# Attention-output transposes moved from the tensor engine to fp16 DMA transposes, with new staging buffers, schedule and FFN bank choice

A Trainium2 kernel in raw Bass, reviewed for correctness before it was run.

## The reference

~~~python
import numpy as np
import jax
import jax.numpy as jnp
def _softmax(x, axis=-1):
    return jax.nn.softmax(x, axis=axis)
def _gelu(x):
    return jax.nn.gelu(x, approximate=True)
def _silu(x):
    return jax.nn.silu(x)
def _sigmoid(x):
    return jax.nn.sigmoid(x)
def _layernorm(x, axis=-1, eps=1e-05):
    m = jnp.mean(x, axis=axis, keepdims=True)
    v = jnp.var(x, axis=axis, keepdims=True)
    return (x - m) / jnp.sqrt(v + eps)
def _scatter_add(tgt, idx, src, axis=0):
    return tgt.at[idx].add(src)
def _segment_sum(src, seg, n):
    return jax.ops.segment_sum(src, seg, n)
kernel_name = 'mk_seq_preln_d1_jaxref_r8_a942a0'
def setup_inputs(seed: int=0):
    np.random.seed(seed)
    _w = jnp.asarray
    def _L0_attn_setup():
        import jax, jax.numpy as jnp
        import numpy as np
        HEAD_SIZE = 64
        key = jax.random.key(seed)
        ks = jax.random.split(key, 5)
        B, N, D, H, E, O = (2, 256, 128, 16, HEAD_SIZE, 128)
        return {'query': jax.random.normal(ks[0], (B, N, D), dtype=jnp.float32), 'Wq': jax.random.normal(ks[1], (H, D, E), dtype=jnp.float32) / np.sqrt(D), 'Wk': jax.random.normal(ks[2], (H, D, E), dtype=jnp.float32) / np.sqrt(D), 'Wv': jax.random.normal(ks[3], (H, D, E), dtype=jnp.float32) / np.sqrt(D), 'Wp': jax.random.normal(ks[4], (H * E, O), dtype=jnp.float32) / np.sqrt(H * E), 'bp': jnp.zeros((O,), dtype=jnp.float32)}
    _L0_attn_in = _L0_attn_setup()
    def _L0_ffn_setup():
        import jax, jax.numpy as jnp
        import numpy as np
        LN_EPS = 1e-05
        def layer_norm(x, g, b):
            mu = jnp.mean(x, axis=-1, keepdims=True)
            var = jnp.mean(jnp.square(x - mu), axis=-1, keepdims=True)
            return (x - mu) * jax.lax.rsqrt(var + LN_EPS) * g + b
        def ternary_quant(w):
            scale = 1.0 / jnp.clip(jnp.mean(jnp.abs(w)), 1e-05)
            wq = jnp.clip(jnp.round(w * scale), -1.0, 1.0) / scale
            return w + jax.lax.stop_gradient(wq - w)
        key = jax.random.key(seed)
        ks = jax.random.split(key, 3)
        dim, hidden = (128, 512)
        B, S = (8, 128)
        x = jax.random.normal(ks[0], (B, S, dim), dtype=jnp.float32)
        w1 = jax.random.normal(ks[1], (hidden, dim), dtype=jnp.float32) * 0.02
        w2 = jax.random.normal(ks[2], (dim, hidden), dtype=jnp.float32) * 0.02
        return {'x': x, 'ln1_g': jnp.ones((dim,), jnp.float32), 'ln1_b': jnp.zeros((dim,), jnp.float32), 'w1': w1, 'b1': jnp.zeros((hidden,), jnp.float32), 'ln2_g': jnp.ones((hidden,), jnp.float32), 'ln2_b': jnp.zeros((hidden,), jnp.float32), 'w2': w2, 'b2': jnp.zeros((dim,), jnp.float32)}
    _L0_ffn_in = _L0_ffn_setup()
    _d = {'L0_attn_query': _L0_attn_in['query'], 'L0_attn_Wq': _L0_attn_in['Wq'], 'L0_attn_Wk': _L0_attn_in['Wk'], 'L0_attn_Wv': _L0_attn_in['Wv'], 'L0_attn_Wp': _L0_attn_in['Wp'], 'L0_attn_bp': _L0_attn_in['bp'], 'L0_ffn_ln1_g': _L0_ffn_in['ln1_g'], 'L0_ffn_ln1_b': _L0_ffn_in['ln1_b'], 'L0_ffn_w1': _L0_ffn_in['w1'], 'L0_ffn_b1': _L0_ffn_in['b1'], 'L0_ffn_ln2_g': _L0_ffn_in['ln2_g'], 'L0_ffn_ln2_b': _L0_ffn_in['ln2_b'], 'L0_ffn_w2': _L0_ffn_in['w2'], 'L0_ffn_b2': _L0_ffn_in['b2']}
    _x0 = _d['L0_attn_query']
    _d['L0_attn_query'] = jax.random.normal(jax.random.fold_in(jax.random.key(seed), 1), (32, 256, 128), dtype=_x0.dtype)
    del _x0
    return _d
def reference(L0_attn_query, L0_attn_Wq, L0_attn_Wk, L0_attn_Wv, L0_attn_Wp, L0_attn_bp, L0_ffn_ln1_g, L0_ffn_ln1_b, L0_ffn_w1, L0_ffn_b1, L0_ffn_ln2_g, L0_ffn_ln2_b, L0_ffn_w2, L0_ffn_b2):
    def _L0_attn_ref(query, Wq, Wk, Wv, Wp, bp):
        import jax, jax.numpy as jnp
        import numpy as np
        HEAD_SIZE = 64
        B, N, D = query.shape
        H, _, E = Wq.shape
        scale = 1.0 / jnp.sqrt(jnp.asarray(E, query.dtype))
        q = jnp.einsum('bnd,hde->bhne', query, Wq) * scale
        k = jnp.einsum('bmd,hde->bhme', query, Wk)
        v = jnp.einsum('bmd,hde->bhme', query, Wv)
        logits = jnp.einsum('bhne,bhme->bhnm', q, k)
        attn = jax.nn.softmax(logits, axis=-1)
        out = jnp.einsum('bhnm,bhme->bnhe', attn, v)
        out = jnp.swapaxes(out, -1, -2).reshape(B, N, E * H)
        return jnp.dot(out, Wp) + bp
    def _L0_ffn_ref(x, ln1_g, ln1_b, w1, b1, ln2_g, ln2_b, w2, b2):
        import jax, jax.numpy as jnp
        import numpy as np
        LN_EPS = 1e-05
        def layer_norm(x, g, b):
            mu = jnp.mean(x, axis=-1, keepdims=True)
            var = jnp.mean(jnp.square(x - mu), axis=-1, keepdims=True)
            return (x - mu) * jax.lax.rsqrt(var + LN_EPS) * g + b
        def ternary_quant(w):
            scale = 1.0 / jnp.clip(jnp.mean(jnp.abs(w)), 1e-05)
            wq = jnp.clip(jnp.round(w * scale), -1.0, 1.0) / scale
            return w + jax.lax.stop_gradient(wq - w)
        h = layer_norm(x, ln1_g, ln1_b)
        h = jnp.einsum('bsd,hd->bsh', h, ternary_quant(w1)) + b1
        h = jax.nn.gelu(h, approximate=False)
        h = layer_norm(h, ln2_g, ln2_b)
        out = jnp.einsum('bsh,dh->bsd', h, ternary_quant(w2)) + b2
        return out
    x = L0_attn_query
    x = x + _L0_attn_ref(_layernorm(x, axis=-1), L0_attn_Wq, L0_attn_Wk, L0_attn_Wv, L0_attn_Wp, L0_attn_bp)
    x = x + _L0_ffn_ref(_layernorm(x, axis=-1), L0_ffn_ln1_g, L0_ffn_ln1_b, L0_ffn_w1, L0_ffn_b1, L0_ffn_ln2_g, L0_ffn_ln2_b, L0_ffn_w2, L0_ffn_b2)
    return x
_drawn_inputs = setup_inputs
def setup_inputs(seed=0):
    import zlib
    import numpy as np
    out = dict(_drawn_inputs(seed))
    spreads = {'L0_attn_bp': (0.0, 0.1),
     'L0_ffn_ln1_g': (1.0, 0.2),
     'L0_ffn_ln1_b': (0.0, 0.312),
     'L0_ffn_b1': (0.0, 0.1),
     'L0_ffn_ln2_g': (1.0, 0.2),
     'L0_ffn_ln2_b': (0.0, 0.294),
     'L0_ffn_b2': (0.0, 0.1)}
    factors = {}
    for name, (base, spread) in spreads.items():
        noise = np.random.default_rng([zlib.crc32(name.encode()), seed]).standard_normal(out[name].shape)
        drawn = base * np.exp(spread * noise) if base else spread * noise
        out[name] = jnp.asarray(drawn.astype(out[name].dtype))
    for name, factor in factors.items():
        out[name] = (out[name] * factor).astype(out[name].dtype)
    return out
~~~

## The kernel before

This version passed the check below.

Parts that the change does not touch are left out, as marked.

~~~python
from contextlib import ExitStack
import concourse.bass as bass
import numpy as np
from concourse import mybir
F32, F16 = mybir.dt.float32, mybir.dt.float16
ALU, ACT, AX = mybir.AluOpType, mybir.ActivationFunctionType, mybir.AxisListType
ROP = bass.bass_isa.ReduceOp
B, N, D = 32, 256, 128
H, E = 16, 64
F = 512
P = 128
NB = N // P
NT = B * NB
HC = H * E // P
FC = F // P
NH = B * H
EPS = 1e-5
TINY = 1e-20
VW = 130
GH = 4
Q_LEAD, MAX_LEAD, PV_LAG = 22, 19, 3
FFN_LEAD = 2
TAIL = 8
P_RING = 4
VALUE_STEPS = (3, 7, 11, 15)
FIRST_VALUE_STEPS = (-3, -2, 2, 6)
PIECE_STEPS = (0, 4, 6, 14)
XT_RING = 3
class Signal:
    def __init__(self, sem, step=1):
        self.sem, self.step, self.count, self.at = sem, step, 0, {}
class Queues:
    def __init__(self):
        self.of = {name: [] for name in ("sp", "act", "pool", "dve", "pe")}
        self.waited = {}
    def do(self, engine, fn, signal=None, key=None):
        if signal is None:
            self.of[engine].append(fn)
            return
        signal.count += signal.step
        signal.at[key] = signal.count
        self.of[engine].append(lambda e: fn(e).then_inc(signal.sem, signal.step))
    def wait(self, engine, signal, key):
        value = signal.at[key]
        if self.waited.get((engine, signal.sem), 0) >= value:
            return
        self.waited[engine, signal.sem] = value
        self.of[engine].append(lambda e: e.wait_ge(signal.sem, value))
    def replay(self, engine, e):
        for fn in self.of[engine]:
            fn(e)
def layer(nc, x_in, wq_in, wk_in, wv_in, wp_in, bp_in, g1_in, lb1_in, w1_in, b1_in,
          g2_in, lb2_in, w2_in, b2_in, out):
    ctx = ExitStack()
    with ctx:
        def sb(name, shape, dt=F32):
            return ctx.enter_context(nc.sbuf_tensor(name, shape, dt))
        def signal(name, step=1):
            return Signal(ctx.enter_context(nc.semaphore(name)), step)
        q = Queues()
        do, wait = q.do, q.wait
        bank = [ctx.enter_context(nc.psum_tensor(f"bank{i}", [P, 512], F32)) for i in range(8)]
        X = sb("X", [P, NT, D])
        ident = sb("ident", [P, P])
        Mh, Ml = sb("Mh", [P, H, D], F16), sb("Ml", [P, H, D], F16)
        Wvh, Wvl = sb("Wvh", [P, H * E], F16), sb("Wvl", [P, H * E], F16)
        Wph, Wpl = sb("Wph", [P, HC, D], F16), sb("Wpl", [P, HC, D], F16)
        T1h, T1l = sb("T1h", [P, F], F16), sb("T1l", [P, F], F16)
        T2h, T2l = sb("T2h", [P, FC, D], F16), sb("T2l", [P, FC, D], F16)
        bias2 = sb("bias2", [P, D])
        bp_all = sb("bp_all", [P, D])
        largest = sb("largest", [P, 20])
        s_exp = sb("s_exp", [P, H])
        s_y, s_f1, s_f2 = sb("s_y", [P, 1]), sb("s_f1", [P, 1]), sb("s_f2", [P, 1])
        half = sb("half", [P, 2])
        xn = sb("xn", [P, NB, D])
        xTh = [sb(f"xTh{i}", [P, N], F16) for i in range(XT_RING)]
        xTl = [sb(f"xTl{i}", [P, N], F16) for i in range(XT_RING)]
        Qh = [sb(f"Qh{i}", [P, H, N], F16) for i in range(2)]
        Ql = [sb(f"Ql{i}", [P, H, N], F16) for i in range(2)]
        negmax = [sb(f"negmax{i}", [P, P]) for i in range(2)]
        shift = [sb(f"shift{i}", [H * NB, P], F16) for i in range(2)]
        V = [sb(f"V{i}", [P, NB, H, VW], F16) for i in range(2)]
        p32 = [sb(f"p32_{i}", [P, NB, N]) for i in range(P_RING)]
        ph = [sb(f"ph{i}", [P, NB, N], F16) for i in range(P_RING)]
        pl = [sb(f"pl{i}", [P, NB, N], F16) for i in range(P_RING)]
        o_part = [sb(f"o_part{i}", [P, NB, E]) for i in range(2)]
        O = [sb(f"O{i}", [P, NB, H, E]) for i in range(2)]
        rsum = [sb(f"rsum{i}", [P, NB, H]) for i in range(2)]
        OTh, OTl = sb("OTh", [P, HC, N], F16), sb("OTl", [P, HC, N], F16)
        st0, mv0 = sb("st0", [P, NB, 6]), sb("mv0", [P, NB, 2])
        ve0, r0 = sb("ve0", [P, NB]), sb("r0", [P, NB])
        st1, mv1 = sb("st1", [P, NB, 6]), sb("mv1", [P, NT, 2])
        ve1, r1 = sb("ve1", [P, NT]), sb("r1", [P, NT])
        setup = ExitStack()
        def tmp(name, shape, dt=F32):
            return setup.enter_context(nc.sbuf_tensor(name, shape, dt))
        W = tmp("W", [P, 3, H * E])
        Wv_last = tmp("Wv_last", [P, H * E])
        WT = O[1][:, :, :, :].rearrange("p t h e -> p (t h e)").rearrange("p (i c d) -> p i c d", i=2, c=HC)
        M32 = O[0][:, :, :, :].rearrange("p t h e -> p (t h e)").rearrange("p (h d) -> p h d", h=H)
        Wp = tmp("Wp", [P, HC, D])
        w1, w2 = tmp("w1", [P, FC, D]), tmp("w2", [P, F])
        g1, lb1, g2, lb2 = tmp("g1", [P, 1]), tmp("lb1", [P, 1]), tmp("g2", [P, FC]), tmp("lb2", [P, FC])
        b1_all, b2_all = tmp("b1_all", [P, F]), tmp("b2_all", [P, D])
        ones = tmp("ones", [P, P])
        part = tmp("part", [P, 20])
        psums, sums = tmp("psums", [P, 2]), tmp("sums", [P, 2])
# ... lines 109 to 120 left out
        x_tok = x_in.rearrange("b (t p) d -> p (b t) d", p=P)
        def load(dst, src, sig, key, **kw):
            do("sp", lambda e: e.dma_start(dst, src, **kw), sig, key)
        def load_w(i, src, sig):
            load(W[:, i, :].rearrange("p (h e) -> p h e", h=H), src.rearrange("h d e -> d h e"), sig, "w")
        def load_x(c):
            tl = slice(NB * edges[c], NB * edges[c + 1])
            load(X[:, tl, :], x_tok[:, tl, :], x_loaded[c], "x")
        load_w(0, wq_in, qk_loaded)
# ... lines 130 to 134 left out
        load_x(1)
        wp_v = wp_in.rearrange("(e c hh) o -> hh e c o", c=HC, hh=2)
        for hh in range(2):
            load(Wp[hh * E:(hh + 1) * E, :, :], wp_v[hh], wp_loaded, "wp")
# ... lines 139 to 148 left out
        s_const, s_id = signal("s_const"), signal("s_ident")
        do("pool", lambda e: e.memset(ident[:, :], 0.0), s_id, "zero")
        do("pool", lambda e: e.memset(half[:, :], -0.5), s_const, "half")
        wait("pool", s_id, "zero")
        do("pool", lambda e: e.affine_select(out=ident[:, :], in_=ident[:, :], compare_op=ALU.not_equal, fill=1.0,
                                             base=0, pattern=[[-1, P]], channel_multiplier=1), s_id, "ident")
        s_dc = signal("s_dve_const")
        for i in range(2):
# ... lines 157 to 171 left out
        def settled(engine):
            if n_step[0]:
                wait(engine, s_w, n_step[0])
        def largest_of(dst, src, key):
            do("dve", lambda e: e.tensor_reduce(dst, src, AX.X, ALU.max, apply_absolute_value=True), s_w, key)
        def over_partitions(cols, key):
            wait("pool", s_w, key)
            do("pool", lambda e: e.partition_all_reduce(largest[:, cols], part[:, cols], P, ROP.max), s_all, key)
        def inverses(cols, key):
            wait("dve", s_all, key)
            step(lambda e: e.tensor_scalar(largest[:, cols], largest[:, cols], TINY, None, ALU.max))
            step(lambda e: e.reciprocal(inv[:, cols], largest[:, cols]))
        def high(src32, hi, key, scale=1.0):
            settled("act")
            if isinstance(scale, float):
                do("act", lambda e: e.activation(hi, src32, ACT.Copy), s_hi, key)
            else:
                do("act", lambda e: e.activation(hi, src32, ACT.Identity, scale=scale), s_hi, key)
        def low(src32, hi, lo, key, scale=None):
            wait("dve", s_hi, key)
            settled("dve")
# ... lines 193 to 196 left out
        t_banks, m_banks = {(0, 0): bank[0], (0, 1): bank[1], (1, 0): bank[2], (1, 1): bank[4]}, bank[5:7] + bank[0:2]
        wait("pe", s_id, "ident")
        wait("pe", qk_loaded, "w")
        for j in range(2):
# ... lines 201 to 306 left out
        def shared_product(stationary, moving, key, fn):
# ... lines 308 to 311 left out
            def out():
                wait("dve", s_fb, key)
                step(lambda e: fn(e, m), key)
            later.append(out)
        def less_last_row():
            shared_product(last, T1, "T1_last", lambda e, m: e.tensor_tensor(T1[:, :], T1[:, :], m[:, :], ALU.subtract))
        def bias1_product():
            step(lambda e: e.tensor_scalar(lbrep1[:, :], ones[:, :], lb1[:, :], None, ALU.mult))
# ... lines 320 to 322 left out
        def bias1_row():
            step(lambda e: e.scalar_tensor_tensor(T1[:, :], b1_all[:, :], ident[:, D - 1:D], T1[:, :], ALU.mult, ALU.add))
        def t1_largest():
            settled("dve")
            largest_of(part[:, 18:19], T1[:, :], "part_t1")
            over_partitions(slice(18, 19), "part_t1")
        def t1_split():
            inverses(slice(18, 19), "part_t1")
            step(lambda e: e.tensor_tensor(s_f1[:, :], rsc[:, 0:1], largest[:, 18:19], ALU.mult))
            high(T1[:, :], T1h[:, :], "T1", inv[:, 18:19])
            later.append(lambda: low(T1[:, :], T1h[:, :], T1l[:, :], "T1", inv[:, 18:19]))
        def gains2():
            settled("dve")
            for c in range(FC):
                fn = (lambda e, c=c: e.tensor_scalar(above[1][:, c * D:(c + 1) * D], tern[1][:, c * D:(c + 1) * D],
                                                     gs2[:, c:c + 1], None, ALU.mult))
                step(fn) if c == FC - 1 else do("dve", fn)
            hi, lo = (T[:, :, :].rearrange("p c d -> p (c d)") for T in (T2h, T2l))
            high(above[1][:, :], hi, "T2")
            later.append(lambda: low(above[1][:, :], hi, lo, "T2"))
        def bias2_product():
            settled("dve")
            for c in range(FC):
                fn = lambda e, c=c: e.tensor_scalar(lbrep2[:, c, :], ones[:, :], lb2[:, c:c + 1], None, ALU.mult)
                step(fn) if c == FC - 1 else do("dve", fn)
            m = misc_take()
            settled("pe")
            for c in range(FC):
# ... lines 351 to 353 left out
            def add():
                wait("dve", s_fb, 1)
                do("dve", lambda e: e.scalar_tensor_tensor(bias2[:, :], m[:, 0:D], rsc[:, 1:2], b2_all[:, :],
                                                           ALU.mult, ALU.add), s_w, "ffn_weights")
            later.append(add)
        pieces = [sum_w1, sum_w2, w_scales, f_scales, lambda: ternary(0), lambda: ternary_out(0), lambda: ternary(1),
                  lambda: ternary_out(1), gains1, less_last_row, bias1_product, bias1_row, t1_largest, t1_split,
                  gains2, bias2_product]
        work_at = {(b, s): [] for b in range(-2, B + 1) for s in range(H)}
        for n, fn in enumerate(pieces):
            work_at[1 + n // len(PIECE_STEPS), PIECE_STEPS[n % len(PIECE_STEPS)]].append(fn)
        for t, fn in ((-22, lambda: m_scaled(1)), (-20, lambda: m_low(1)), (-15, v_largest), (-12, v_split),
                      (8, p_largest), (12, p_high), (18, p_low)):
            work_at[divmod(t, H)].append(fn)
        s_st, s_r0, s_xn, s_xbp = signal("s_ln_stats"), signal("s_ln_root"), signal("s_xn"), signal("s_x_plus_bp")
        s_misc = signal("s_misc_ready")
        s_mhi, s_mlo = signal("s_misc_hi"), signal("s_misc_lo")
        s_q, s_qhi, s_qlo = signal("s_q"), signal("s_q_hi"), signal("s_q_lo")
        s_q32, s_qlp = signal("s_q_copied"), signal("s_q_lo_pool")
        s_ms, s_mx = signal("s_max_scores"), signal("s_max")
        s_sh = [signal(f"s_shift{i}", 16) for i in range(2)]
        s_sc, s_exp_done, s_ph, s_pl = signal("s_scores"), signal("s_exp"), signal("s_p_hi"), signal("s_p_lo")
        s_pv, s_o1, s_o, s_on = signal("s_pv"), signal("s_o_part"), signal("s_o"), signal("s_o_normal")
        s_x1 = signal("s_x1_stats")
        sc_bank, pv_bank, misc_banks = bank[0:2], bank[4:6], (bank[3], bank[7])
        ms_bank = lambda g: bank[5] if g < MAX_LEAD and g % 2 else bank[2]
        q_bank = lambda g: bank[4] if g < Q_LEAD and g // 2 % 2 else bank[6]
        early = lambda g: g < Q_LEAD
        q_low_of = lambda g: s_qlp if early(g) else s_qlo
        q_read_of = lambda g: s_q32 if early(g) else s_qlo
        q_copy = lambda g: p32[g // 2 % P_RING]
        ms_last, q_last = {}, {}
        misc_reader, misc_turn = [None, None], [0]
        def misc_take():
            misc_turn[0] ^= 1
            if misc_reader[misc_turn[0]]:
                wait("pe", *misc_reader[misc_turn[0]])
            return misc_banks[misc_turn[0]]
        def misc_read(sig, key):
            misc_reader[misc_turn[0]] = (sig, key)
        later = []
        def norm_stats(b):
            wait("dve", x_of[b], "x")
# ... lines 397 to 411 left out
        def norm_apply(b):
            wait("dve", s_r0, b)
            wait("dve", s_st, ("mv", b))
            if b:
                wait("dve", s_misc, ("xT", b - 1))
            for t in range(NB):
                do("dve", lambda e, t=t: e.tensor_scalar(xn[:, t, 0:D - 1], X[:, NB * b + t, 0:D - 1], mv0[:, t, 0:1],
                                                         r0[:, t:t + 1], ALU.subtract, ALU.mult), s_xn, b)
        def add_bp(b):
            wait("pool", s_xn, b)
            wait("pool", bp_loaded, "bp")
            tiles = X[:, NB * b:NB * b + NB, :]
            do("pool", lambda e: e.tensor_tensor(tiles, tiles, bp_all[:, :].unsqueeze(1).to_broadcast([P, NB, D]), ALU.add),
               s_xbp, b)
        def low_part(lo, src, hi, key):
            def fn():
                wait("dve", s_mhi, key)
                do("dve", lambda e: e.tensor_tensor(lo, src, hi, ALU.subtract), s_mlo, key)
            misc_read(s_mlo, key)
            later.append(fn)
        def x_transposed(b):
            r = b % XT_RING
            misc = misc_take()
            wait("pe", s_xn, b)
            wait("pe", s_dc, "consts")
            for t in range(NB):
                do("pe", lambda e, t=t: e.transpose(misc[:, t * P:(t + 1) * P], xn[:, t, :], ident[:, :]),
                   *((s_misc, ("xT", b)) if t == NB - 1 else ()))
            wait("act", s_misc, ("xT", b))
            if b >= XT_RING:
                wait("act", s_sc, H * (b - XT_RING) + H - 1)
            do("act", lambda e: e.activation(xTh[r][:, :], misc[:, 0:N], ACT.Copy), s_mhi, ("xT", b))
            low_part(xTl[r][:, :], misc[:, 0:N], xTh[r][:, :], ("xT", b))
        def queries(g):
            b, h, r = g // H, g % H, (g // H) % XT_RING
            wait("pe", s_mlo, ("xT", b))
            wait("pe", s_w, ("M", h // 8))
            dst = q_bank(g)
# ... lines 450 to 488 left out
        def max_out(g):
            b, h = g // H, g % H
            wait("dve", s_ms, g)
            if b >= 2:
                wait("dve", s_misc, ("shift", b - 2))
            do("dve", lambda e: e.tensor_reduce(negmax[b % 2][:, NB * h:NB * h + NB],
                                                ms_bank(g)[:, :].rearrange("p (t m) -> p t m", t=NB),
                                                AX.X, ALU.max, negate=True), s_mx, g)
        def shift_rows(b):
# ... lines 498 to 501 left out
            def out_and_over():
                wait("dve", s_misc, ("shift", b))
                if b >= 2:
                    wait("dve", s_sh[b % 2], b - 2)
                do("dve", lambda e: e.tensor_copy(shift[b % 2][:, :], misc[0:H * NB, 0:P]), s_mlo, ("shift", b))
                wait("sp", s_mlo, ("shift", b))
                wait("sp", q_low_of(H * b + H - 2), H * b + H - 2)
                do("sp", lambda e: e.dma_start(Qh[b % 2][D - 1:D, :, :].rearrange("p h (t n) -> p (h t) n", t=NB),
                                               shift[b % 2][:, :]), s_sh[b % 2], b)
            later.append(out_and_over)
        def scores(g):
# ... lines 513 to 517 left out
            for t in range(NB):
                o = sc_bank[g % 2][:, t * N:(t + 1) * N]
                for n, (xt, qq) in enumerate(((xTh, Qh), (xTh, Ql), (xTl, Qh))):
                    do("pe", lambda e, o=o, xt=xt, qq=qq, t=t, n=n: e.matmul(
                        o, xt[r][:, t * P:(t + 1) * P], qq[b % 2][:, h, :], start=n == 0, stop=n == 2),
# ... lines 523 to 533 left out
        def split_p(g):
            i = g % P_RING
            wait("act", s_exp_done, g)
            if g >= P_RING:
                wait("act", s_pv, g - P_RING)
                wait("pool", s_pv, g - P_RING)
            do("act", lambda e: e.activation(ph[i][:, :, :], p32[i][:, :, :], ACT.Copy), s_ph, g)
            wait("pool", s_ph, g)
            do("pool", lambda e: e.tensor_tensor(pl[i][:, :, :], p32[i][:, :, :], ph[i][:, :, :], ALU.subtract), s_pl, g)
        def values(b, m, half_):
            r, cols = b % XT_RING, slice(half_ * 512, half_ * 512 + 512)
            h0 = half_ * 8
            misc = misc_take()
            wait("pe", s_mlo, ("xT", b))
            wait("pe", s_all, "Wv")
            for n, (xt, w) in enumerate(((xTh, Wvh), (xTh, Wvl), (xTl, Wvh))):
                do("pe", lambda e, xt=xt, w=w, n=n: e.matmul(misc[:, :], xt[r][:, m * P:(m + 1) * P], w[:, cols],
                                                             start=n == 0, stop=n == 2),
                   *((s_misc, ("V", b, m, half_)) if n == 2 else ()))
            key = ("V", b, m, half_)
            src = misc[:, :].rearrange("p (h e) -> p h e", h=8)
            hi, lo = V[b % 2][:, m, h0:h0 + 8, E:2 * E], V[b % 2][:, m, h0:h0 + 8, 0:E]
            wait("act", s_misc, key)
            if b >= 2:
                wait("act", s_pv, H * (b - 2) + H - 1)
            do("act", lambda e: e.activation(hi, src, ACT.Copy), s_mhi, key)
            low_part(lo, src, hi, key)
        def weighted(g):
            b, h, i = g // H, g % H, g % P_RING
            wait("pe", s_pl, g)
            for m in range(NB):
                wait("pe", s_mlo, ("V", b, m, h // 8))
            if g >= 2:
                wait("pe", s_o, g - 2)
# ... lines 568 to 570 left out
                wait("pe", s_mx, ms_last[id(pv_bank[g])])
            for t in range(NB):
                for m in range(NB):
                    for pp, lo in ((ph, 0), (pl, E)):
                        do("pe", lambda e, t=t, m=m, pp=pp, lo=lo: e.matmul(
                            pv_bank[g % 2][:, t * N + lo:t * N + 2 * E + 1], pp[i][:, m, t * P:(t + 1) * P],
                            V[b % 2][:, m, h, lo:2 * E + 1], start=m == 0 and lo == 0, stop=m == NB - 1 and lo == E),
                            *((s_pv, g) if (t, m, lo) == (NB - 1, NB - 1, E) else ()))
        def weighted_out(g):
            b, h = g // H, g % H
            src = pv_bank[g % 2][:, :].rearrange("p (t n) -> p t n", t=NB)
            wait("act", s_pv, g)
            if g >= 2:
                wait("act", s_o, g - 2)
            do("act", lambda e: e.activation(o_part[g % 2][:, :, :], src[:, :, E:2 * E], ACT.Copy), s_o1, g)
            def add():
                wait("dve", s_o1, g)
                if b >= 2:
                    wait("dve", s_misc, ("OT", b - 2, h // GH))
                    wait("dve", s_on, (b - 2, h // GH))
                do("dve", lambda e: e.reciprocal(rsum[b % 2][:, :, h], src[:, :, 2 * E]))
                do("dve", lambda e: e.tensor_tensor(O[b % 2][:, :, h, :], src[:, :, 0:E], o_part[g % 2][:, :, :], ALU.add),
                   s_o, g)
            later.append(add)
        def normalise(b, k):
            h0 = GH * k
            wait("pool", s_o, H * b + h0 + GH - 1)
            tile = O[b % 2][:, :, h0:h0 + GH, :]
            do("pool", lambda e: e.tensor_tensor(tile, tile, rsum[b % 2][:, :, h0:h0 + GH].unsqueeze(3)
                                                 .to_broadcast([P, NB, GH, E]), ALU.mult), s_on, (b, k))
        def outputs_transposed(b, k):
            misc = misc_take()
            wait("pe", s_on, (b, k))
            key = ("OT", b, k)
            for cc in range(2):
                for t in range(NB):
                    h0 = GH * k + 2 * cc
                    do("pe", lambda e, cc=cc, t=t, h0=h0: e.transpose(
                        misc[:, (cc * NB + t) * P:(cc * NB + t + 1) * P],
                        O[b % 2][:, t, h0:h0 + 2, :].rearrange("p h e -> p (h e)"), ident[:, :]),
                        *((s_misc, key) if (cc, t) == (1, NB - 1) else ()))
            src = misc[:, :].rearrange("p (c n) -> p c n", c=2)
            hi, lo = OTh[:, 2 * k:2 * k + 2, :], OTl[:, 2 * k:2 * k + 2, :]
            wait("act", s_misc, key)
            if b:
                wait("act", s_misc, ("y", b - 1))
            do("act", lambda e: e.activation(hi, src, ACT.Copy), s_mhi, key)
            low_part(lo, src, hi, key)
        y_bank = [None]
        def project(b, t):
            if t == 0:
                y_bank[0] = misc_take()
                wait("pe", s_mlo, ("OT", b, H // GH - 1))
                wait("pe", s_w, "Wp")
            misc = y_bank[0]
            for c in range(HC):
                for n, (o, w) in enumerate(((OTh, Wph), (OTh, Wpl), (OTl, Wph))):
                    do("pe", lambda e, c=c, n=n, o=o, w=w: e.matmul(
                        misc[:, t * D:(t + 1) * D], o[:, c, t * P:(t + 1) * P], w[:, c, :],
                        start=(c, n) == (0, 0), stop=(c, n) == (HC - 1, 2)),
                        *((s_misc, ("y", b)) if (t, c, n) == (NB - 1, HC - 1, 2) else ()))
        def residual(b):
            misc = y_bank[0]
            tiles = X[:, NB * b:NB * b + NB, :]
            def add():
                wait("dve", s_misc, ("y", b))
                wait("dve", s_xbp, b)
                do("dve", lambda e: e.scalar_tensor_tensor(tiles, misc[:, 0:NB * D].rearrange("p (t d) -> p t d", t=NB),
                                                           s_y[:, :], tiles, ALU.mult, ALU.add), s_mlo, ("y", b))
            later.append(add)
            misc_reader[misc_banks.index(misc)] = (s_mlo, ("y", b))
        def ffn_stats(b):
            wait("dve", s_mlo, ("y", b))
            for t in range(NB):
                do("dve", lambda e, t=t: e.bn_stats(st1[:, t, :], X[:, NB * b + t, :]), s_x1, ("st", b))
            wait("dve", s_x1, ("st", b))
            for t in range(NB):
                do("dve", lambda e, t=t: e.bn_aggr(mv1[:, NB * b + t, :], st1[:, t, :]), s_x1, ("mv", b))
        s_r1 = signal("s_ffn_root")
        def ffn_root(b):
            tl = slice(NB * b, NB * b + NB)
            wait("pool", s_x1, ("mv", b))
            do("pool", lambda e: e.tensor_scalar(ve1[:, tl], mv1[:, tl, 1], 1.0 + EPS, EPS * EPS, ALU.mult, ALU.add),
# ... lines 654 to 656 left out
        def batch_work(b, s):
            ok = lambda c: 0 <= c < B
            if s == 8 and 3 <= b + 3 < B or (b, s) == (0, 2):
                norm_stats(b + 3 if s == 8 else 2)
                norm_root(b + 3 if s == 8 else 2)
            if s == 9 and 3 <= b + 3 < B or (b, s) in ((0, 4), (-1, 4)):
                norm_apply(b + 3 if s == 9 else b + 2)
                add_bp(b + 3 if s == 9 else b + 2)
            if s == 6 and ok(b + 2) and b >= -1:
                x_transposed(b + 2)
            if s in VALUE_STEPS and 1 <= b + 1 < B:
                n = VALUE_STEPS.index(s)
                values(b + 1, n % 2, n // 2)
            if H * b + s in FIRST_VALUE_STEPS:
                n = FIRST_VALUE_STEPS.index(H * b + s)
                values(0, n % 2, n // 2)
            if s == 13 and ok(b + 1):
                shift_rows(b + 1)
            for k, (at, back) in enumerate(((7, 0), (11, 0), (15, 0), (3, 1))):
                if s == at and ok(b - back):
                    normalise(b - back, k)
            if s == (8 if b < B else 6) and ok(b - 1):
                project(b - 1, 0)
            if s == (9 if b < B else 6) and ok(b - 1):
                project(b - 1, 1)
                residual(b - 1)
            for k, (at, back) in enumerate(((9, 0), (13, 0), (1, 1), (5, 1))):
                if s == at and ok(b - back):
                    outputs_transposed(b - back, k)
            for fn in work_at[b, s]:
                fn()
            if s == (11 if b < B else 7) and ok(b - 1):
                ffn_stats(b - 1)
                ffn_root(b - 1)
        live = lambda g: 0 <= g < NH
        norm_stats(0)
        norm_root(0)
        m_largest(0)
        norm_apply(0)
        add_bp(0)
        x_transposed(0)
        m_scaled(0)
        m_largest(1)
        v_less_last()
        later.pop()()
        m_low(0)
        norm_stats(1)
        norm_root(1)
        def attention_step(t):
            held, later[:] = list(later), []
            if live(t - 1 + MAX_LEAD):
                max_out(t - 1 + MAX_LEAD)
# ... lines 709 to 718 left out
            if live(t + MAX_LEAD):
                max_scores(t + MAX_LEAD)
            if t % 2 == 0 and live(t + Q_LEAD):
                queries(t + Q_LEAD)
                queries_out(t + Q_LEAD)
# ... lines 724 to 727 left out
        L_YT, L_YLO, L_HID, L_STAT, L_NORM, L_ZT, L_ZLO, L_OUT, L_SUM = 1, 2, 3, 4, 6, 7, 8, 9, 10
        A_RING = 5
        y = [sb(f"y{i}", [P, D]) for i in range(2)]
        yTh = [sb(f"yTh{i}", [P, P], F16) for i in range(3)]
        yTl = [sb(f"yTl{i}", [P, P], F16) for i in range(3)]
        a = [sb(f"a{i}", [P, F]) for i in range(A_RING)]
        z = [sb(f"z{i}", [P, F]) for i in range(2)]
        zTh = [sb(f"zTh{i}", [P, FC, P], F16) for i in range(3)]
        zTl = [sb(f"zTl{i}", [P, FC, P], F16) for i in range(3)]
        st2 = [sb(f"st2_{i}", [P, 6]) for i in range(2)]
        mv2 = [sb(f"mv2_{i}", [P, 2]) for i in range(A_RING)]
        ve2 = [sb(f"ve2_{i}", [P, 1]) for i in range(A_RING)]
        r2 = [sb(f"r2_{i}", [P, 1]) for i in range(A_RING)]
        nm2 = [sb(f"nm2_{i}", [P, 1]) for i in range(A_RING)]
        s_y1, s_yt, s_yhi, s_ylo = signal("s_ffn_y"), signal("s_ffn_yT"), signal("s_ffn_y_hi"), signal("s_ffn_y_lo")
        s_pre, s_a, s_st2, s_r2, s_nm2 = (signal(f"s_ffn_{n}") for n in ("pre", "gelu", "stats2", "root2", "negmean"))
        s_z, s_zt, s_zhi, s_zlo = (signal(f"s_ffn_{n}") for n in ("z", "zT", "z_hi", "z_lo"))
        s_xb, s_f, s_out = signal("s_ffn_x_plus_bias"), signal("s_ffn_out"), signal("s_ffn_sum")
        s_store = signal("s_store", 16)
        yT_bank, pre_bank, z_bank, f_bank = (bank[2], bank[6]), bank[0:2], bank[4:6], (bank[3], bank[7])
        STORE = 4
        out_tok = out.rearrange("b (t p) d -> p (b t) d", p=P)
        def free(engine, sig, i, ring):
            if i >= ring:
                wait(engine, sig, i - ring)
        def f_y(i):
            wait("dve", s_r1, i // NB)
            free("dve", s_yt, i, 2)
            do("dve", lambda e: e.tensor_scalar(y[i % 2][:, 0:D - 1], X[:, i, 0:D - 1], mv1[:, i, 0:1], r1[:, i:i + 1],
                                                ALU.subtract, ALU.mult), s_y1, i)
        def f_bias(i):
            wait("pool", s_y1, i)
            do("pool", lambda e: e.tensor_tensor(X[:, i, :], X[:, i, :], bias2[:, :], ALU.add), s_xb, i)
        def f_yT(i):
            wait("pe", s_y1, i)
            wait("pe", s_mx, NH - 1)
            wait("pe", s_qlo, NH - 2)
            free("pe", s_ylo, i, 2)
            do("pe", lambda e: e.transpose(yT_bank[i % 2][:, 0:P], y[i % 2][:, :], ident[:, :]), s_yt, i)
        def f_yhi(i):
            wait("act", s_yt, i)
            free("act", s_pre, i, 3)
            do("act", lambda e: e.activation(yTh[i % 3][:, :], yT_bank[i % 2][:, 0:P], ACT.Copy), s_yhi, i)
        def f_ylo(i):
            wait("dve", s_yhi, i)
            free("dve", s_pre, i, 3)
            do("dve", lambda e: e.tensor_tensor(yTl[i % 3][:, :], yT_bank[i % 2][:, 0:P], yTh[i % 3][:, :], ALU.subtract),
               s_ylo, i)
        def f_hidden(i):
            wait("pe", s_ylo, i)
            wait("pe", s_exp_done, NH - 1)
            free("pe", s_a, i, 2)
            o = pre_bank[i % 2][:, :]
            do("pe", lambda e: e.matmul(o, yTh[i % 3][:, :], T1h[:, :], start=True, stop=False))
            do("pe", lambda e: e.matmul(o, yTh[i % 3][:, :], T1l[:, :], start=False, stop=False))
            do("pe", lambda e: e.matmul(o, yTl[i % 3][:, :], T1h[:, :], start=False, stop=True), s_pre, i)
        def f_gelu(i):
            wait("act", s_pre, i)
            free("act", s_z, i, A_RING)
            free("act", s_st2, i, A_RING)
            do("act", lambda e: e.activation(a[i % A_RING][:, :], pre_bank[i % 2][:, :], ACT.Gelu, scale=s_f1[:, :]), s_a, i)
        def f_stats(i):
            k = i % A_RING
# ... lines 791 to 818 left out
        def f_zT(i):
            wait("pe", s_z, i)
            wait("pe", s_o, NH - 1)
            free("pe", s_zlo, i, 2)
            for c in range(FC):
                do("pe", lambda e, c=c: e.transpose(z_bank[i % 2][:, c * P:(c + 1) * P], z[i % 2][:, c * P:(c + 1) * P],
                                                    ident[:, :]), *((s_zt, i) if c == FC - 1 else ()))
        z_ps = lambda i: z_bank[i % 2][:, :].rearrange("p (c n) -> p c n", c=FC)
        def f_zhi(i):
            wait("act", s_zt, i)
            free("act", s_f, i, 3)
            do("act", lambda e: e.activation(zTh[i % 3][:, :, :], z_ps(i), ACT.Copy), s_zhi, i)
        def f_zlo(i):
            wait("dve", s_zhi, i)
            free("dve", s_f, i, 3)
            do("dve", lambda e: e.tensor_tensor(zTl[i % 3][:, :, :], z_ps(i), zTh[i % 3][:, :, :], ALU.subtract), s_zlo, i)
        def f_out(i):
            wait("pe", s_zlo, i)
            wait("pe", s_mlo, ("y", B - 1))
            free("pe", s_out, i, 2)
            for c in range(FC):
                for n, (zz, w) in enumerate(((zTh, T2h), (zTh, T2l), (zTl, T2h))):
                    do("pe", lambda e, c=c, n=n, zz=zz, w=w: e.matmul(
                        f_bank[i % 2][:, 0:D], zz[i % 3][:, c, :], w[:, c, :], start=(c, n) == (0, 0),
                        stop=(c, n) == (FC - 1, 2)), *((s_f, i) if (c, n) == (FC - 1, 2) else ()))
        def f_sum(i):
            wait("dve", s_f, i)
            wait("dve", s_xb, i)
            do("dve", lambda e: e.scalar_tensor_tensor(X[:, i, :], f_bank[i % 2][:, 0:D], s_f2[:, :], X[:, i, :],
                                                       ALU.mult, ALU.add), s_out, i)
            if i % STORE == STORE - 1:
                tl = slice(i + 1 - STORE, i + 1)
                wait("sp", s_out, i)
                do("sp", lambda e: e.dma_start(out_tok[:, tl, :], X[:, tl, :]), s_store, i)
        for i in range(2):
            do("dve", lambda e, i=i: e.memset(y[i][:, D - 1:D], 1.0), *((s_dc, "y") if i else ()))
        for eng in ("pe", "pool"):
            wait(eng, s_w, "ffn_weights")
        turns = ((L_NORM, f_norm), (L_HID, f_hidden), (L_ZT, f_zT), (L_OUT, f_out), (L_YT, f_yT),
                 (L_HID, f_gelu), (L_ZT, f_zhi), (L_YT, f_yhi),
                 (L_STAT, f_stats), (L_ZLO, f_zlo), (L_STAT, f_variance), (L_STAT, f_root), (L_STAT, f_negmean),
                 (L_YLO, f_ylo), (0, f_y), (0, f_bias), (L_SUM, f_sum))
        def ffn_turn(t):
            for lag, fn in turns:
                if 0 <= t - lag < NT:
                    fn(t - lag)
        for t in range(NT + L_SUM):
            if t < FFN_LEAD + TAIL:
                attention_step(NH - FFN_LEAD + t)
            ffn_turn(t)
        wait("sp", s_store, NT - 1)
        block = ctx.enter_context(nc.Block())
        @block.sync
        def _(e):
            q.replay("sp", e)
        @block.scalar
        def _(e):
# ... lines 876 to 885 left out
_INS = ["L0_attn_query", "L0_attn_Wq", "L0_attn_Wk", "L0_attn_Wv", "L0_attn_Wp", "L0_attn_bp",
        "L0_ffn_ln1_g", "L0_ffn_ln1_b", "L0_ffn_w1", "L0_ffn_b1", "L0_ffn_ln2_g", "L0_ffn_ln2_b", "L0_ffn_w2", "L0_ffn_b2"]
def kernel(**inputs):
# ... lines 889 to 892 left out
    for name in _INS:
        a = np.ascontiguousarray(inputs[name])
        arrays[f"in_{name}"] = a
        args.append(nc.dram_tensor(f"in_{name}", a.shape, mybir.dt.from_np(a.dtype), kind="ExternalInput").ap())
    result = nc.dram_tensor("result", (B, N, D), F32, kind="ExternalOutput").ap()
    layer(nc, *args, result)
    r = run_bass_kernel_spmd(nc, [arrays], core_ids=[0])
    return r.results[0]["result"]
~~~

## The change

The change takes the transposes of the normalised attention output off the tensor engine and the shared PSUM banks. Each group of four heads is split into fp16 high and low parts in token layout by ScalarE and VectorE. Each half of eight heads is then transposed by one SBUF-to-SBUF DMA on the SP queue, and the projection reads the result directly. The last projection, the tail length and the FFN output banks are re-timed to match.

~~~diff
--- before.py
+++ after.py
@@ -17,11 +17,12 @@
 EPS = 1e-5
 TINY = 1e-20
 VW = 130
 GH = 4
+HH = 8
 Q_LEAD, MAX_LEAD, PV_LAG = 22, 19, 3
 FFN_LEAD = 2
-TAIL = 8
+TAIL = 9
 P_RING = 4
 VALUE_STEPS = (3, 7, 11, 15)
 FIRST_VALUE_STEPS = (-3, -2, 2, 6)
 PIECE_STEPS = (0, 4, 6, 14)
@@ -86,9 +87,10 @@
         pl = [sb(f"pl{i}", [P, NB, N], F16) for i in range(P_RING)]
         o_part = [sb(f"o_part{i}", [P, NB, E]) for i in range(2)]
         O = [sb(f"O{i}", [P, NB, H, E]) for i in range(2)]
         rsum = [sb(f"rsum{i}", [P, NB, H]) for i in range(2)]
-        OTh, OTl = sb("OTh", [P, HC, N], F16), sb("OTl", [P, HC, N], F16)
+        O16 = [sb(f"O16_{i}", [P, NB, 2, HH * E], F16) for i in range(H // HH)]
+        OT = [sb(f"OT{i}", [P, NB, 2, HH * E // P, P], F16) for i in range(H // HH)]
         st0, mv0 = sb("st0", [P, NB, 6]), sb("mv0", [P, NB, 2])
         ve0, r0 = sb("ve0", [P, NB]), sb("r0", [P, NB])
         st1, mv1 = sb("st1", [P, NB, 6]), sb("mv1", [P, NT, 2])
         ve1, r1 = sb("ve1", [P, NT]), sb("r1", [P, NT])
@@ -374,8 +376,9 @@
         s_sh = [signal(f"s_shift{i}", 16) for i in range(2)]
         s_sc, s_exp_done, s_ph, s_pl = signal("s_scores"), signal("s_exp"), signal("s_p_hi"), signal("s_p_lo")
         s_pv, s_o1, s_o, s_on = signal("s_pv"), signal("s_o_part"), signal("s_o"), signal("s_o_normal")
         s_x1 = signal("s_x1_stats")
+        s_ot = signal("s_outputs_transposed", 16)
         sc_bank, pv_bank, misc_banks = bank[0:2], bank[4:6], (bank[3], bank[7])
         ms_bank = lambda g: bank[5] if g < MAX_LEAD and g % 2 else bank[2]
         q_bank = lambda g: bank[4] if g < Q_LEAD and g // 2 % 2 else bank[6]
         early = lambda g: g < Q_LEAD
@@ -585,10 +588,9 @@
             do("act", lambda e: e.activation(o_part[g % 2][:, :, :], src[:, :, E:2 * E], ACT.Copy), s_o1, g)
             def add():
                 wait("dve", s_o1, g)
                 if b >= 2:
-                    wait("dve", s_misc, ("OT", b - 2, h // GH))
-                    wait("dve", s_on, (b - 2, h // GH))
+                    wait("dve", s_mhi, ("O", b - 2, h // GH))
                 do("dve", lambda e: e.reciprocal(rsum[b % 2][:, :, h], src[:, :, 2 * E]))
                 do("dve", lambda e: e.tensor_tensor(O[b % 2][:, :, h, :], src[:, :, 0:E], o_part[g % 2][:, :, :], ALU.add),
                    s_o, g)
             later.append(add)
@@ -597,37 +599,40 @@
             wait("pool", s_o, H * b + h0 + GH - 1)
             tile = O[b % 2][:, :, h0:h0 + GH, :]
             do("pool", lambda e: e.tensor_tensor(tile, tile, rsum[b % 2][:, :, h0:h0 + GH].unsqueeze(3)
                                                  .to_broadcast([P, NB, GH, E]), ALU.mult), s_on, (b, k))
-        def outputs_transposed(b, k):
-            misc = misc_take()
-            wait("pe", s_on, (b, k))
-            key = ("OT", b, k)
-            for cc in range(2):
-                for t in range(NB):
-                    h0 = GH * k + 2 * cc
-                    do("pe", lambda e, cc=cc, t=t, h0=h0: e.transpose(
-                        misc[:, (cc * NB + t) * P:(cc * NB + t + 1) * P],
-                        O[b % 2][:, t, h0:h0 + 2, :].rearrange("p h e -> p (h e)"), ident[:, :]),
-                        *((s_misc, key) if (cc, t) == (1, NB - 1) else ()))
-            src = misc[:, :].rearrange("p (c n) -> p c n", c=2)
-            hi, lo = OTh[:, 2 * k:2 * k + 2, :], OTl[:, 2 * k:2 * k + 2, :]
-            wait("act", s_misc, key)
+        def split_outputs(b, k):
+            c, j = divmod(k, HH // GH)
+            cols = slice(j * GH * E, (j + 1) * GH * E)
+            src = O[b % 2][:, :, GH * k:GH * k + GH, :].rearrange("p t h e -> p t (h e)")
+            hi, lo = O16[c][:, :, 0, cols], O16[c][:, :, 1, cols]
+            wait("act", s_on, (b, k))
             if b:
-                wait("act", s_misc, ("y", b - 1))
-            do("act", lambda e: e.activation(hi, src, ACT.Copy), s_mhi, key)
-            low_part(lo, src, hi, key)
+                wait("act", s_ot, (b - 1, c))
+            do("act", lambda e: e.activation(hi, src, ACT.Copy), s_mhi, ("O", b, k))
+            def o_low():
+                wait("dve", s_mhi, ("O", b, k))
+                do("dve", lambda e: e.tensor_tensor(lo, src, hi, ALU.subtract), s_mlo, ("O", b, k))
+            later.append(o_low)
+        def transpose_outputs(b, c):
+            wait("sp", s_mlo, ("O", b, (c + 1) * HH // GH - 1))
+            if b:
+                wait("sp", s_misc, ("y", b - 1))
+            do("sp", lambda e: e.dma_start_transpose(OT[c][:, :, :, :, :].rearrange("p t s c n -> p (t s c) n"),
+                                                     O16[c][:, :, :, :].rearrange("p t s f -> p (t s f)")), s_ot, (b, c))
         y_bank = [None]
         def project(b, t):
             if t == 0:
                 y_bank[0] = misc_take()
-                wait("pe", s_mlo, ("OT", b, H // GH - 1))
+                for c in range(H // HH):
+                    wait("pe", s_ot, (b, c))
                 wait("pe", s_w, "Wp")
             misc = y_bank[0]
             for c in range(HC):
-                for n, (o, w) in enumerate(((OTh, Wph), (OTh, Wpl), (OTl, Wph))):
+                for n, (part_, w) in enumerate(((0, Wph), (0, Wpl), (1, Wph))):
+                    o = OT[c // (HC * HH // H)][:, t, part_, c % (HC * HH // H), :]
                     do("pe", lambda e, c=c, n=n, o=o, w=w: e.matmul(
-                        misc[:, t * D:(t + 1) * D], o[:, c, t * P:(t + 1) * P], w[:, c, :],
+                        misc[:, t * D:(t + 1) * D], o, w[:, c, :],
                         start=(c, n) == (0, 0), stop=(c, n) == (HC - 1, 2)),
                         *((s_misc, ("y", b)) if (t, c, n) == (NB - 1, HC - 1, 2) else ()))
         def residual(b):
             misc = y_bank[0]
@@ -674,19 +679,23 @@
                 shift_rows(b + 1)
             for k, (at, back) in enumerate(((7, 0), (11, 0), (15, 0), (3, 1))):
                 if s == at and ok(b - back):
                     normalise(b - back, k)
-            if s == (8 if b < B else 6) and ok(b - 1):
+            split_last, transpose_last, project_0, project_1, stats = (5, 6, 9, 10, 12) if b < B else (4, 5, 7, 7, 8)
+            if s == project_0 and ok(b - 1):
                 project(b - 1, 0)
-            if s == (9 if b < B else 6) and ok(b - 1):
+            if s == project_1 and ok(b - 1):
                 project(b - 1, 1)
                 residual(b - 1)
-            for k, (at, back) in enumerate(((9, 0), (13, 0), (1, 1), (5, 1))):
+            for k, (at, back) in enumerate(((9, 0), (13, 0), (1, 1), (split_last, 1))):
                 if s == at and ok(b - back):
-                    outputs_transposed(b - back, k)
+                    split_outputs(b - back, k)
+            for c, (at, back) in enumerate(((14, 0), (transpose_last, 1))):
+                if s == at and ok(b - back):
+                    transpose_outputs(b - back, c)
             for fn in work_at[b, s]:
                 fn()
-            if s == (11 if b < B else 7) and ok(b - 1):
+            if s == stats and ok(b - 1):
                 ffn_stats(b - 1)
                 ffn_root(b - 1)
         live = lambda g: 0 <= g < NH
         norm_stats(0)
@@ -743,11 +752,14 @@
         s_pre, s_a, s_st2, s_r2, s_nm2 = (signal(f"s_ffn_{n}") for n in ("pre", "gelu", "stats2", "root2", "negmean"))
         s_z, s_zt, s_zhi, s_zlo = (signal(f"s_ffn_{n}") for n in ("z", "zT", "z_hi", "z_lo"))
         s_xb, s_f, s_out = signal("s_ffn_x_plus_bias"), signal("s_ffn_out"), signal("s_ffn_sum")
         s_store = signal("s_store", 16)
-        yT_bank, pre_bank, z_bank, f_bank = (bank[2], bank[6]), bank[0:2], bank[4:6], (bank[3], bank[7])
+        yT_bank, pre_bank, z_bank = (bank[2], bank[6]), bank[0:2], bank[4:6]
         STORE = 4
         out_tok = out.rearrange("b (t p) d -> p (b t) d", p=P)
+        def f_bank(i):
+            y_at = misc_banks.index(y_bank[0])
+            return misc_banks[y_at if i % 2 else 1 - y_at]
         def free(engine, sig, i, ring):
             if i >= ring:
                 wait(engine, sig, i - ring)
         def f_y(i):
@@ -833,19 +845,20 @@
             free("dve", s_f, i, 3)
             do("dve", lambda e: e.tensor_tensor(zTl[i % 3][:, :, :], z_ps(i), zTh[i % 3][:, :, :], ALU.subtract), s_zlo, i)
         def f_out(i):
             wait("pe", s_zlo, i)
-            wait("pe", s_mlo, ("y", B - 1))
+            if i < 2:
+                wait("pe", *misc_reader[misc_banks.index(f_bank(i))])
             free("pe", s_out, i, 2)
             for c in range(FC):
                 for n, (zz, w) in enumerate(((zTh, T2h), (zTh, T2l), (zTl, T2h))):
                     do("pe", lambda e, c=c, n=n, zz=zz, w=w: e.matmul(
-                        f_bank[i % 2][:, 0:D], zz[i % 3][:, c, :], w[:, c, :], start=(c, n) == (0, 0),
+                        f_bank(i)[:, 0:D], zz[i % 3][:, c, :], w[:, c, :], start=(c, n) == (0, 0),
                         stop=(c, n) == (FC - 1, 2)), *((s_f, i) if (c, n) == (FC - 1, 2) else ()))
         def f_sum(i):
             wait("dve", s_f, i)
             wait("dve", s_xb, i)
-            do("dve", lambda e: e.scalar_tensor_tensor(X[:, i, :], f_bank[i % 2][:, 0:D], s_f2[:, :], X[:, i, :],
+            do("dve", lambda e: e.scalar_tensor_tensor(X[:, i, :], f_bank(i)[:, 0:D], s_f2[:, :], X[:, i, :],
                                                        ALU.mult, ALU.add), s_out, i)
             if i % STORE == STORE - 1:
                 tl = slice(i + 1 - STORE, i + 1)
                 wait("sp", s_out, i)
~~~

## The check

The check is the build for the chip, then a run in the instruction-level simulator with its race detector on. The run must end, and the outputs must be finite and agree with the reference within bounds. The ways it can end:

A. it passes
B. a data race: two accesses to the same memory (SBUF, PSUM or DRAM) that nothing orders, a PSUM bank conflict among them
C. a semaphore race: a wait that different increments can meet, or an increment or clear that is not ordered with a wait and can change what the wait sees
D. deadlock or hang: instructions wait on each other for ever, whether the build finds the cycle, the simulator stops, or the run times out
E. NaN or inf turns up in an output or on the way
F. wrong values: finite, but they differ from the reference by more than the check allows
G. a read of memory that was never written or still holds another tile's data, or an access out of bounds
H. the build refuses the kernel: no space, an operand or instruction that the hardware rules do not allow, or a check of the builder such as low-precision accumulation
I. the chip stops the program with an error

## The review, before the run

**Space and layout.** `O16` and `OT` take 4 KiB per partition for each of two halves, 16 KiB against the former 8 KiB. The visible permanent buffers come to about 158 KiB. The visible setup temporaries add about 27 KiB, and the hidden ones must fit in what is left of roughly 208 KiB. That looks feasible but cannot be proved from the listing.

The transpose reads `[128, 2048]` fp16 and writes `[128, 16, 128]`. Block `(t, s, c)` holds 128 features, two heads of 64, which matches the `hh e` rows of `Wp`. The selection `c // 4`, `c % 4` is right. The dtype is 2 bytes and 128 partitions is a multiple of 16. All transposes are issued from SP, so there is a single crossbar stream. Acceptance of the 3-D destination is a small build risk.

**`O` and `rsum` reuse.** `add` now waits only on `s_mhi ("O", b - 2, h // GH)`. ScalarE waited on `s_on` before that increment, so Pool's read of `rsum` and its write of `O` are covered. `o_low` also reads `O`, but on DVE and a whole batch earlier, with DVE self-waits between. Safe.

**`O16` fill.** SP waits on `s_mlo` for k = 1 or k = 3. DVE finishes in order, and each `o_low` waited on its `s_mhi`, so both parts of the half are complete. Safe.

**`OT` reuse.** SP waits on `s_misc ("y", b - 1)`, the last matmul that reads the previous contents. Safe.

**Emission order.** `o_low` from step 13 runs with the held work of step 14, before `transpose_outputs`. In the tail the steps are split 4, transpose 5, project 7, residual add 8, stats 8. `TAIL = 9` emits steps 0 to 8. Every wait names something already emitted, so no cycle appears.

**Misc and FFN banks.** A steady batch makes 7 takes: one xT, four V, one shift, one y. The last two takes are y(30) and y(31), on opposite banks. `f_out(0)` is emitted at t = 9, after step (32, 7) has set `y_bank`. It uses the y(30) bank and waits on that reader. `f_out(1)` at t = 10 waits on y(31), which was emitted in that step's held work. Safe.

**Numerics.** The high and low parts are the same fp16 split as before, taken before the transpose instead of after. Safe.

**`s_ot`, the place that deserves the least trust.** One semaphore serves both halves: `s_ot = signal("s_outputs_transposed", 16)`. Transpose (b,0) is issued at step (b,14) and (b,1) at step (b+1,6). Before the second, SP waits on `s_mlo ("O", b, 3)` and `s_misc ("y", b - 1)`. Neither implies that (b,0) has finished. ScalarE's split of k = 3 waits on `(b - 1, 1)`, not on `(b, 0)`.

The first waits for (b,0) are in `project(b, 0)` and `split_outputs(b + 1, 0)`, both emitted at step (b+1,9). Both transposes may therefore be in flight together.

For b = 0 the targets are 16 and 32. A wait for 16 can be met by a mixture of increments from (0,0) and (0,1) while (0,0) is still moving. PE then also waits for 32, which repairs its data. ScalarE waits for 16 alone and overwrites `O16[0]`, which (0,0) reads. The pattern recurs each batch at 32b+16. It does not spread across batches, because (b+1,0) is issued only after PE has seen both halves through `s_misc ("y", b)`.

The Trainium skill's DMA page says completion is not FIFO per issuing engine and asks for one semaphore per in-flight slot. In this kernel `s_sh` has one per parity, `x_loaded[c]` one per chunk, and `s_store` is waited on only at its final total. In simulated time the first DMA probably finishes long before the second starts, so values would come out right. A detector that goes by ordering should still object to the wait.

Chances: A 0.28, B 0.06, C 0.50, D 0.02, E 0.01, F 0.03, G 0.01, H 0.08, I 0.01.

Forecast: C

## The result

The version failed with a semaphore race.

~~~text
SemaphoreRace: PE (I-15998) waits for semaphore $151 s_outputs_transposed >= 16, which can be met by SP (I-83) (incremented it to 16) and also by SP (I-85) (incremented it to 32): on hardware the wait may pass after either.
~~~

## The repair

A later version passed the same check. Against the failing version:

~~~diff
--- before.py
+++ after.py
@@ -371,19 +371,19 @@
         s_misc = signal("s_misc_ready")
         s_mhi, s_mlo = signal("s_misc_hi"), signal("s_misc_lo")
         s_q, s_qhi, s_qlo = signal("s_q"), signal("s_q_hi"), signal("s_q_lo")
         s_q32, s_qlp = signal("s_q_copied"), signal("s_q_lo_pool")
         s_ms, s_mx = signal("s_max_scores"), signal("s_max")
         s_sh = [signal(f"s_shift{i}", 16) for i in range(2)]
         s_sc, s_exp_done, s_ph, s_pl = signal("s_scores"), signal("s_exp"), signal("s_p_hi"), signal("s_p_lo")
         s_pv, s_o1, s_o, s_on = signal("s_pv"), signal("s_o_part"), signal("s_o"), signal("s_o_normal")
         s_x1 = signal("s_x1_stats")
-        s_ot = signal("s_outputs_transposed", 16)
+        s_ot = [signal(f"s_outputs_transposed{c}", 16) for c in range(H // HH)]
         sc_bank, pv_bank, misc_banks = bank[0:2], bank[4:6], (bank[3], bank[7])
         ms_bank = lambda g: bank[5] if g < MAX_LEAD and g % 2 else bank[2]
         q_bank = lambda g: bank[4] if g < Q_LEAD and g // 2 % 2 else bank[6]
         early = lambda g: g < Q_LEAD
         q_low_of = lambda g: s_qlp if early(g) else s_qlo
         q_read_of = lambda g: s_q32 if early(g) else s_qlo
         q_copy = lambda g: p32[g // 2 % P_RING]
         ms_last, q_last = {}, {}
         misc_reader, misc_turn = [None, None], [0]
@@ -601,36 +601,36 @@
             do("pool", lambda e: e.tensor_tensor(tile, tile, rsum[b % 2][:, :, h0:h0 + GH].unsqueeze(3)
                                                  .to_broadcast([P, NB, GH, E]), ALU.mult), s_on, (b, k))
         def split_outputs(b, k):
             c, j = divmod(k, HH // GH)
             cols = slice(j * GH * E, (j + 1) * GH * E)
             src = O[b % 2][:, :, GH * k:GH * k + GH, :].rearrange("p t h e -> p t (h e)")
             hi, lo = O16[c][:, :, 0, cols], O16[c][:, :, 1, cols]
             wait("act", s_on, (b, k))
             if b:
-                wait("act", s_ot, (b - 1, c))
+                wait("act", s_ot[c], b - 1)
             do("act", lambda e: e.activation(hi, src, ACT.Copy), s_mhi, ("O", b, k))
             def o_low():
                 wait("dve", s_mhi, ("O", b, k))
                 do("dve", lambda e: e.tensor_tensor(lo, src, hi, ALU.subtract), s_mlo, ("O", b, k))
             later.append(o_low)
         def transpose_outputs(b, c):
             wait("sp", s_mlo, ("O", b, (c + 1) * HH // GH - 1))
             if b:
                 wait("sp", s_misc, ("y", b - 1))
             do("sp", lambda e: e.dma_start_transpose(OT[c][:, :, :, :, :].rearrange("p t s c n -> p (t s c) n"),
-                                                     O16[c][:, :, :, :].rearrange("p t s f -> p (t s f)")), s_ot, (b, c))
+                                                     O16[c][:, :, :, :].rearrange("p t s f -> p (t s f)")), s_ot[c], b)
         y_bank = [None]
         def project(b, t):
             if t == 0:
                 y_bank[0] = misc_take()
                 for c in range(H // HH):
-                    wait("pe", s_ot, (b, c))
+                    wait("pe", s_ot[c], b)
                 wait("pe", s_w, "Wp")
             misc = y_bank[0]
             for c in range(HC):
                 for n, (part_, w) in enumerate(((0, Wph), (0, Wpl), (1, Wph))):
                     o = OT[c // (HC * HH // H)][:, t, part_, c % (HC * HH // H), :]
                     do("pe", lambda e, c=c, n=n, o=o, w=w: e.matmul(
                         misc[:, t * D:(t + 1) * D], o, w[:, c, :],
                         start=(c, n) == (0, 0), stop=(c, n) == (HC - 1, 2)),
                         *((s_misc, ("y", b)) if (t, c, n) == (NB - 1, HC - 1, 2) else ()))
~~~

## Why

**The fault.** Both halves of every batch increment one semaphore, `s_ot = signal("s_outputs_transposed", 16)`. `transpose_outputs(b, c)` adds 16 under the key `(b, c)`. `Queues.do` numbers increments in code order with `signal.count += signal.step`, so `(0, 0)` gets the value 16 and `(0, 1)` the value 32. In general `(b, 0)` is 32b + 16 and `(b, 1)` is 32b + 32.

For every batch but the last, `batch_work` issues half 0 at step (b, 14) and half 1 at step (b+1, 6), from the entries `((14, 0), (transpose_last, 1))`. The first waits on `(b, 0)` come at step (b+1, 9), after both have been queued on SP. One is in `project(b, 0)` on PE. The other is in `split_outputs(b + 1, 0)` on ScalarE.

Nothing holds the second transpose until the first has landed. For c = 1, SP waits on the low split of k = 3 and, for b > 0, on `wait("sp", s_misc, ("y", b - 1))`. The k = 3 split on ScalarE waits on `s_ot` only for `(b - 1, 1)`, and for b = 0 not at all. None of these follows `(b, 0)`, and issue order on SP does not give completion order.

**The message.** The value 16 belongs to the key `(0, 0)` alone. On PE only `wait("pe", s_ot, (b, c))` in `project(0, 0)` uses it, so that is the reported wait. In code order SP's increments to 16 and 32 are transposes `(0, 0)` and `(0, 1)`. With nothing ordering the first's completion before the second, the tool finds that either could meet the wait for 16.

PE's next wait, for 32, is exact. It needs both full counts, and `(1, 0)` cannot start before PE signals `("y", 0)`. PE's data is therefore safe behind it.

ScalarE has no such second wait before it writes. `split_outputs(1, 0)` waits for 16 and then overwrites `O16[0]`, which `(0, 0)` reads. `o_low` follows it on VectorE. This is the same ambiguity with a real hazard behind it. The report names only PE.

**The repair.** It makes `s_ot` a list with one semaphore for each c, and moves the increment in `transpose_outputs` and the waits in `split_outputs` and `project` to `s_ot[c]` with the key b. All four changed lines belong to the fix.

It is a cure. On `s_ot[c]` the next transpose `(b + 1, c)` is issued after `s_misc ("y", b)`. PE reaches that signal only after `wait("pe", s_ot[c], b)`. At most one transpose per semaphore is in flight, and the value 16(b + 1) has one possible source. The repaired version passed the check.

Dropping PE's wait for 16 and keeping only 32 would leave ScalarE's wait as it was; not run.

These parts of the change were left alone by the repair and did not have to change for the check to pass: the fp16 layout of `O16` and `OT`, `TAIL = 9`, the new steps, `f_bank`, and the waits of `f_out`.

**Not settled.** No run shows whether the two transposes overlap in time, or whether the failing version's values would have come out right. No run shows whether the tool would have reported ScalarE's wait next.

## On a chip

Yes in principle: if `(0, 0)` is still moving while increments of `(0, 1)` fill the count, ScalarE can pass its wait for 16 and overwrite `O16[0]` under the transpose that reads it, giving wrong values with no error. This rests on the code and on the Trainium skill's DMA page, which says that two DMAs in flight on one semaphore can satisfy a wait before the earlier one has fully landed. The transposes are issued eight steps apart, and no hardware run shows how often they would overlap.

## The review in hindsight

The forecast was right, and for the right cause. The deciding step was to list what SP waits on before `(b, 1)` and ask whether any of it follows `(b, 0)`: "Neither implies that (b,0) has finished." The review then checked an indirect path, ScalarE's k = 3 split, and found that it waits on `(b - 1, 1)`.

Placing the first waits at step (b+1, 9), after both issues, and giving the values 16 and 32 for b = 0 predicted the numbers in the report.

It also separated the two waiters correctly. PE is covered by its following wait for 32, while ScalarE has the wait for 16 alone. The tool reported the PE wait, which agrees with the review's remark that a detector going by ordering should object even where values come out right.

The comparison with `s_sh`, one semaphore per parity, showed the kernel's own pattern that the new signal departed from. No real flaw stands out in the steps that led to the forecast.

## What to carry to other kernels

When a change adds DMAs that share a semaphore, find for each intermediate count the first wait on it. Then check that the next DMA on that semaphore is issued only after such a wait, directly or through a chain of signals. Issue order on one queue does not count, since the skill's DMA page says completion is not FIFO per issuing engine.
A later wait for the full total may protect one engine while another relies on the partial count, so check every waiter. Here one semaphore per buffer removed the ambiguity, because each buffer's next transpose was already held behind PE's wait for the previous one.
